# A change to a kernel

A Trainium2 kernel in raw Bass. Each change is traced through the code before it is run; then its result is given, and at the end why.

## The inputs

From the reference program:

~~~python
kernel_name = 'mk_conv_preact_d2_conv_nchw32_r2_93db34'
~~~

The reference program's inputs, by name, type and shape:

~~~text
x: float32 [8, 32, 256, 256]
L0_conv_finsler_params: float32 [32, 6]
L1_conv_proj_w: float32 [32, 32, 1, 1]
L1_conv_proj_b: float32 [32]
L1_conv_dw_w: float32 [32, 1, 3, 3]
L1_conv_dw_b: float32 [32]
L1_conv_bn_g: float32 [32]
L1_conv_bn_b: float32 [32]
L1_conv_off_w: float32 [2, 32, 1, 1]
~~~

## The kernel

This version passes the check below. Parts that the changes do not touch are left out, as marked.

~~~python
from contextlib import ExitStack
import concourse.bass as bass
import numpy as np
from concourse import mybir
F32 = mybir.dt.float32
ALU = mybir.AluOpType
ACT = mybir.ActivationFunctionType
DVE_ONLY = [mybir.EngineType.DVE]
ACT_ONLY = [mybir.EngineType.Activation]
PE_ONLY = [mybir.EngineType.PE]
POOL_ONLY = [mybir.EngineType.Pool]
SP_ONLY = [mybir.EngineType.SP]
P = 128
CH = 32
IMG = P // CH
H = W = 256
GROUPS = 8 // IMG
R = 5
KS = 2 * R + 1
WR = 16
WIN = H // WR
NWIN = GROUPS * WIN
UR, UC = WR + 2 * R, W + 2 * R
CR = 8
CPW = WR // CR
NEG = -1e30
EPS = 1e-5
ALPHA = 0.65
EXPO = 2.0 * ALPHA / (2.0 * ALPHA - 1.0)
# ... lines 30 to 35 stand in the diff
CHAINS = ((0, "left"), (1, "right"), (2, "right"), (3, "right"), (4, "right"), (5, "right"))
NPOOL, NDMA = 16, 16
CLAMPED = (1, 5, 9, 12, 16, 20)
# ... lines 39 to 64 left out
def shape_constants():
# ... lines 66 to 74 left out
    rows = np.stack(basis + [radial]).astype(np.float32).reshape(1, 7 * KS * KS)
    p = np.arange(P)
    ident = np.eye(P, dtype=np.float32)
    pair_mean = (p[:, None] // 2 == p[None, :] // 2).astype(np.float32) * np.float32(0.5)
    channel_mean = (p[:, None] % CH == p[None, :] % CH).astype(np.float32) * np.float32(1.0 / IMG)
    same_image = (p[:, None] // CH == p[None, :] // CH).astype(np.float32)
    return np.repeat(rows, P, 0), np.stack([ident, pair_mean, channel_mean, same_image], 1).copy()
def build(nc, x, params, proj_w, basis_in, mats_in, out):
    x_pl = x.rearrange("b c h w -> (b c) (h w)")
    out_pl = out.rearrange("b c h w -> (b c) (h w)")
    x1_pl = nc.dram_tensor("x1_scratch", (GROUPS * P, H * W), F32, kind="Internal").ap()
    h_pl = nc.dram_tensor("h_scratch", (GROUPS * P, H * W), F32, kind="Internal").ap()
    with ExitStack() as ctx:
        def sb(name, shape):
            return ctx.enter_context(nc.sbuf_tensor(name, shape, F32))
        mats = sb("mats", [P, 4, P])
        par = sb("par", [P, COL_END])
        kt = sb("kt", [P, GROUPS, KS * KS])
        nkt = sb("nkt", [P, GROUPS, KS * KS])
        gap_r = sb("gap_r", [P, GROUPS, KS * KS])
        gap_l = sb("gap_l", [P, GROUPS, KS * KS])
        shift1 = sb("shift1", [P, NWIN + 1])
# ... lines 97 to 102 stand in the diff
        with ExitStack() as windows:
            u = [windows.enter_context(nc.sbuf_tensor(f"u{s}", [P, UR, UC], F32)) for s in range(2)]
            dx = [windows.enter_context(nc.sbuf_tensor(f"dx{s}", [P, UR, UC], F32)) for s in range(2)]
# ... lines 106 to 120 stand in the diff
def load_window(nc, sp, x_pl, u, outside, win_loaded, slot, w, g, top=False, bottom=False):
    split = R + WR if bottom else R
    for lo, hi in ((0, split), (split, UR)):
        if (top and lo == 0) or (bottom and lo > 0):
            rows = outside[:]
        else:
            rows = x_pl[g * P:(g + 1) * P, bass.ds((w * WR + (lo - R)) * W, (hi - lo) * W)] \
                .rearrange("p (r w) -> p r w", w=W)
        sp.dma_start(u[slot][:, lo:hi, R:R + W], rows).then_inc(win_loaded[slot], 16)
def difference(nc, u, dx, dx_ready, buf, piece):
# ... lines 131 to 137 stand in the diff
    TILES = H * W // TILE
    SUB = TILE // BANK
    with ExitStack() as ctx:
        xt = ctx.enter_context(nc.sbuf_tensor("xt", [P, SLOTS, TILE], F32))
        stats = ctx.enter_context(nc.sbuf_tensor("stats", [P, GROUPS, TILES * SUB * 6], F32))
        bas = ctx.enter_context(nc.sbuf_tensor("bas", [P, 7, KS * KS], F32))
# ... lines 144 to 149 stand in the diff
        step = ctx.enter_context(nc.semaphore("step"))
        angle_ready = ctx.enter_context(nc.semaphore("angle_ready"))
        exp_ready = ctx.enter_context(nc.semaphore("exp_ready"))
        pads_set = ctx.enter_context(nc.semaphore("pads_set1"))
        moments_ready = ctx.enter_context(nc.semaphore("moments_ready"))
        means_ready = ctx.enter_context(nc.semaphore("means_ready"))
        var_ready = ctx.enter_context(nc.semaphore("var_ready"))
        std_ready = ctx.enter_context(nc.semaphore("std_ready"))
        mv = small[:, 0:4].rearrange("p (g t) -> p g t", t=2)
# ... lines 159 to 161 left out
        nbias = small[:, 12:14]
        std = small[:, 18:20]
        gm = small[:, 14:18].rearrange("p (g t) -> p g t", t=2)
        with nc.Block() as block:
            @block.sync
            def _(sp):
                sp.dma_start(bas[:].rearrange("p k n -> p (k n)"), basis_in).then_inc(consts_loaded, 16)
                sp.dma_start(par[:], params).then_inc(consts_loaded, 16)
                sp.dma_start(mats[:], mats_in).then_inc(consts_loaded, 16)
                for g in range(GROUPS):
# ... lines 172 to 177 left out
                    with nc.Fori(1, TILES // SLOTS, engines=SP_ONLY) as i:
                        for s in range(SLOTS):
                            sp.wait_ge(tile_used, i * SLOTS + (g * TILES + s + 1 - SLOTS))
# ... lines 181 to 186 stand in the diff
            @block.gpsimd
            def _(pool):
                pool.wait_ge(pads_set, 1)
# ... lines 190 to 193 left out
            def _(dve):
                steps = [0]
                def link(ins):
# ... lines 197 to 202 stand in the diff
                    nc.vector.memset(dx[s][:, :, UC - 1:UC], 0.0)
                nc.vector.memset(outside[:], NEG).then_inc(pads_set, 1)
                link(nc.vector.memset(eps[:], EPS))
# ... lines 206 to 211 left out
                nc.vector.sem_inc(angle_ready, 1)
# ... lines 213 to 216 left out
                for g in range(GROUPS):
                    with nc.Fori(0, TILES // SLOTS, engines=DVE_ONLY) as i:
                        for s in range(SLOTS):
                            dve.wait_ge(tile_loaded[s], i * 16 + (g * (TILES // SLOTS) + 1) * 16)
                            for j in range(SUB):
                                at = i * (SLOTS * SUB * 6) + (s * SUB + j) * 6
                                last = nc.vector.bn_stats(stats[:, g, bass.ds(at, 6)],
                                                          xt[:, s, j * BANK:(j + 1) * BANK])
                            last.then_inc(tile_used, 1)
# ... lines 226 to 230 left out
                nc.vector.tensor_copy(mom[:, :, 0], mv[:, :, 0]).then_inc(moments_ready, 1)
# ... lines 232 to 240 left out
                for g in range(GROUPS):
                    link(nc.vector.tensor_scalar(kt[:, g, :], ang[:], std[:, g:g + 1], None, ALU.mult))
                    link(nc.vector.tensor_scalar(nkt[:, g, :], kt[:, g, :], -1.0, None, ALU.mult))
                    link(nc.vector.tensor_tensor(gap_r[:, g, 0:n - 1], kt[:, g, 0:n - 1], kt[:, g, 1:n], ALU.subtract))
                    link(nc.vector.tensor_tensor(gap_l[:, g, 1:n], kt[:, g, 1:n], kt[:, g, 0:n - 1], ALU.subtract))
# ... lines 246 to 251 stand in the diff
            def _(act):
                act.wait_ge(angle_ready, 1)
# ... lines 254 to 256 left out
                nc.scalar.activation(std, var, ACT.Sqrt, bias=eps[:, 0:1]).then_inc(std_ready, 1)
            @block.tensor
            def _(pe):
                pe.wait_ge(moments_ready, 1)
# ... lines 261 to 266 stand in the diff
    GROUP_PIECES = len(FIRST_PIECES) + (WIN - 1) * len(NEXT_PIECES)
    D_TURNS = POOL_ORDER.count("d")
# ... lines 269 to 275 left out
    HR = CR // 2
# ... lines 277 to 290 left out
    with ExitStack() as ctx:
        def sb(name, shape):
            return ctx.enter_context(nc.sbuf_tensor(name, shape, F32))
        def sem(name):
            return ctx.enter_context(nc.semaphore(name))
# ... lines 296 to 302 left out
        pads_set = sem("pads_set")
# ... lines 304 to 337 left out
        with nc.Block() as block:
# ... lines 339 to 527 left out
            def _(dve):
# ... lines 529 to 572 left out
                def join(c, s, k):
                    dve.wait_ge(a_done, at(c, NA, NA))
                    for h in range(2):
                        dve.wait_ge(chain_taken[h], at(c, NCHAIN, NCHAIN))
                    nc.vector.tensor_tensor(acc_a[:], acc_a[:], acc_b[:], ALU.max).then_inc(merged, 1)
                    dve.wait_ge(x1_squared, c + 1)
                    dve.wait_ge(merged, at(c, 1, 1))
                    passed(dve, dve_turns)
                    top = k * CR + R
                    nc.vector.scalar_tensor_tensor(out=x1[:], in0=acc_a[:], scalar=rstd[:, g:g + 1],
                                                   in1=u[s][:, top:top + CR, R:R + W], op0=ALU.mult, op1=ALU.add,
                                                   accum_out=sums1[:, 0, bass.ds(c + 1, 1)]).then_inc(joined, 1)
                for g in range(GROUPS):
                    with nc.Fori(0, WIN // 2, engines=DVE_ONLY, hint_back_edge=True) as i:
                        for s in range(2):
                            for k in range(CPW):
# ... lines 589 to 592 left out
                                for kind, j in numbered(DVE_ORDER):
                                    if kind in "01":
                                        merge_chain(c, int(kind), j)
# ... lines 596 to 614 stand in the diff
        tap_b = sb("tap_b", [P, WR, W])
        zero = sb("zero", [P, 1])
# ... lines 617 to 624 stand in the diff
        mom = sb("mom", [P, 2, GROUPS])
        gm = sb("gm2", [P, 2, GROUPS])
        var = sb("var2", [P, GROUPS])
        std = sb("std2", [P, GROUPS])
# ... lines 629 to 645 stand in the diff
        taps_ready = sem("taps_ready")
        h_chain = sem("h_chain")
        act_taps = sem("act_taps")
        pool_adds = sem("pool_adds")
        h_stored = [sem(f"h_stored{s}") for s in range(2)]
        h_summed = sem("h_summed")
        obar_ready = sem("obar_ready")
        hbar_ready = sem("hbar_ready")
        CHAIN = 9 - TAPS_PE - TAPS_ACT
        HALVES = 2
        HALF_ROWS = WR // HALVES
        ADDS = 2 * HALVES
# ... lines 658 to 663 stand in the diff
                def load(n):
                    g, w = divmod(n, WIN)
                    top, bottom = w == 0, w == WIN - 1
                    lo, rows = (1, HR - 1) if top else (0, HR - 1 if bottom else HR)
                    first = w * (WR * W) + (0 if top else -W)
                    sp.dma_start(xs[n % 2][:, lo:lo + rows, :],
                                 x1_pl[g * P:(g + 1) * P, first:first + rows * W]
# ... lines 671 to 684 stand in the diff
                for s in range(2):
                    sp.wait_ge(h_stored[s], (NWIN // 2) * 16)
            @block.tensor
            def _(pe):
# ... lines 689 to 698 stand in the diff
                pe.wait_ge(obar_ready, 1)
                nc.tensor.matmul(hp[1][:, 0, 0:GROUPS], channel_mean, obar[:], start=True, stop=True) \
                    .then_inc(hbar_ready, 1)
# ... lines 702 to 719 stand in the diff
                    part = n * PARTS + q
                    pe.wait_ge(evacuated, n * NPROJ + (q + 3))
                    if part >= 3:
                        pe.wait_ge(h_chain, steps_done[part - 3, CHAIN - 1])
                    for r in range(0, QR, 2):
                        for t in range(TAPS_PE):
                            ty, tx = divmod(t, 3)
                            top = q * QR + r + ty
                            last = nc.tensor.matmul(hp[part % 3][:, r:r + 2, :], diag[:, t, :],
                                                    o[n % 3][:, top:top + 2, tx:tx + W],
                                                    start=(t == 0), stop=(t == TAPS_PE - 1))
# ... lines 731 to 736 stand in the diff
                    taps(n, 1)
                    project(n, 5)
                    if n + 1 < NWIN:
# ... lines 740 to 747 left out
            @block.scalar
            def _(act):
# ... lines 750 to 762 stand in the diff
                    at = 2 if e == 0 else 0
                    act.wait_ge(projected, n * NPROJ + (e + 1))
# ... lines 765 to 771 stand in the diff
                    act.wait_ge(evacuated, n * NPROJ + (4, NPROJ)[half])
                    if which == 0:
                        if n >= 2:
                            act.wait_ge(pool_adds, (n - 2) * ADDS + (2 * half + 2))
                            act.wait_ge(h_summed, (n - 2) * 2 + 2)
                        dst = tap_a[n % 2]
                    else:
                        if n >= 1:
                            act.wait_ge(pool_adds, (n - 1) * ADDS + (2 * half + 1))
                        dst = tap_b
                    t = 9 - TAPS_ACT + which
                    ty, tx = divmod(t, 3)
                    lo = half * HALF_ROWS
                    nc.scalar.activation(dst[:, lo:lo + HALF_ROWS, :],
# ... lines 786 to 793 stand in the diff
                        sum_h(n - 2, 0)
                    evacuate(n, 5)
                    if n + 1 < NWIN:
# ... lines 797 to 803 left out
                    tap(n, 0, 1)
                    if n + 1 < NWIN:
# ... lines 806 to 814 stand in the diff
                for n in range(NWIN):
                    for half in range(HALVES):
                        rows = slice(half * HALF_ROWS, (half + 1) * HALF_ROWS)
                        pool.wait_ge(act_taps, n * (2 * HALVES) + 2 * half + 2)
                        nc.gpsimd.tensor_tensor(tap_a[n % 2][:, rows, :], tap_a[n % 2][:, rows, :], tap_b[:, rows, :],
                                                ALU.add).then_inc(pool_adds, 1)
                        pool.wait_ge(pool_adds, n * ADDS + 2 * half + 1)
                        pool.wait_ge(h_chain, steps_done[n * PARTS + 2 * half + 1, CHAIN - 1])
                        nc.gpsimd.tensor_tensor(h[n % 2][:, rows, :], h[n % 2][:, rows, :], tap_a[n % 2][:, rows, :],
                                                ALU.add).then_inc(pool_adds, 1)
            @block.vector
            def _(dve):
                steps = [0]
                def link(ins):
# ... lines 829 to 835 stand in the diff
                link(nc.vector.tensor_scalar(mom[:], mom[:], 1.0 / (H * W), None, ALU.mult))
                nc.vector.tensor_tensor(mom[:, 0, :], mom[:, 0, :], shift1[:, 1:NWIN + 1:WIN], ALU.add) \
# ... lines 838 to 850 left out
                link(nc.vector.tensor_tensor(ybar[:, 0, :], ybar[:, 0, :], conv_in[:, :, 0], ALU.mult))
                link(nc.vector.tensor_tensor(gm[:, 0, :], gm[:, 0, :], shift1[:, 1:NWIN + 1:WIN], ALU.subtract))
# ... lines 853 to 874 stand in the diff
                    link(nc.vector.tensor_scalar(evac[:, 1, :, lo:hi], evac[:, 1, :, lo:hi], cb[:, g:g + 1], None,
# ... lines 876 to 882 stand in the diff
                    ty, tx = divmod(t, 3)
                    out = hp[part % 3][:]
# ... lines 885 to 888 left out
                    if k == CHAIN - 1:
                        out = h[n % 2][:, q * QR:(q + 1) * QR, :]
                        if q == 0 and n >= 2:
                            dve.wait_ge(h_stored[n % 2], (n // 2) * 16)
                            dve.wait_ge(h_summed, n * 2 - 2)
                    nc.vector.scalar_tensor_tensor(
                        out=out, in0=o[n % 3][:, q * QR + ty:(q + 1) * QR + ty, tx:tx + W],
                        scalar=par[:, COL_DW + t:COL_DW + t + 1],
# ... lines 897 to 916 stand in the diff
        dd = [sb(f"dd{s}", [P, VR, W]) for s in range(2)]
        dh = [sb(f"dh{s}", [P, VR, W]) for s in range(2)]
# ... lines 919 to 927 stand in the diff
        tx = [ctx.enter_context(nc.psum_tensor(f"tx{s}", [P, PR, W], F32)) for s in range(2)]
        ty = [ctx.enter_context(nc.psum_tensor(f"ty{s}", [P, PR, W], F32)) for s in range(2)]
        step = sem("step3")
        moments_ready = sem("moments_ready3")
        means_ready = sem("means_ready3")
# ... lines 933 to 940 stand in the diff
        off_y = sem("off_y")
        tanh_x = sem("tanh_x")
        tanh_y = sem("tanh_y")
        diffs = sem("diffs")
        hor_ready = sem("hor_ready")
        x_scaled = sem("x_scaled")
        f_ready = sem("f_ready")
        w_ready = sem("w_ready")
        z_added = sem("z_added")
        res_ready = sem("res_ready")
        stored = [sem(f"stored{s}") for s in range(2)]
        act_turns, sp_turns = sem("act_turns3"), sem("sp_turns3")
        NPART = 2 * NALL
        HOR0, XSC0, F0, W0, D0, R0 = 3, 3, 3, 1, 6, 4
        with nc.Block() as block:
# ... lines 956 to 978 stand in the diff
                        if n > 0:
                            sp.wait_ge(z_added, 2 * n)
                        load_x(n + XS - 1)
                    if n + 3 < NALL:
                        sp.wait_ge(ge_ready, n + 2)
                        load_h(n + 3)
                    sp.wait_ge(res_ready, R0 + 2 * n + 2)
                    sp.dma_start(out_pl[g * P:(g + 1) * P, w * (VR * W):(w + 1) * (VR * W)],
                                 res[n % 2][:].rearrange("p r w -> p (r w)")).then_inc(stored[n % 2], 16)
                for s in range(XS):
                    sp.wait_ge(xw_loaded[s], (NALL // XS) * 16)
                for s in range(2):
                    sp.wait_ge(hw_loaded[s], (NALL // 2) * 16)
                    sp.wait_ge(stored[s], (NALL // 2 + 1) * 16)
            @block.tensor
            def _(pe):
                def offset_x(n, s, p):
                    pe.wait_ge(ge_ready, n + 1)
                    pe.wait_ge(f_ready, n * 2 + (p - 1 + F0))
                    for r in range(0, PR, 2):
                        last = nc.tensor.matmul(tx[p][:, r:r + 2, :], off[:, 1, :],
# ... lines 1000 to 1041 left out
            def _(act):
                def make_y(n, s, loads):
                    act.wait_ge(xw_loaded[s % XS], loads * 16)
                    act.wait_ge(diffs, n * 3 + (D0 - 3))
                    passed(act, act_turns)
                    for k, (lo, hi) in enumerate(((0, VR), (VR, VR + 1))):
                        nc.scalar.activation(y[s % 2][:, lo:hi, 0:W], xw[s % XS][:, lo:hi, :], ACT.Identity,
                                             bias=tab[:, 2 * k + 1, bass.ds(n, 1)],
                                             scale=tab[:, 2 * k, bass.ds(n, 1)]).then_inc(y_ready, 1)
                def make_ge(n, s, loads):
                    act.wait_ge(hw_loaded[s % 2], loads * 16)
                    act.wait_ge(off_y, n * 2 - 2)
                    nc.scalar.activation(ge[s % 2][:], hw[s % 2][:], ACT.Gelu, bias=bn[:, 3:4], scale=bn[:, 2:3]) \
                        .then_inc(ge_ready, 1)
# ... lines 1056 to 1061 left out
                def window(n, s, ge_loads, y_loads, ahead=3):
# ... lines 1063 to 1070 left out
                        make_tanh_x(n + 2, 0)
                    if ahead > 0:
# ... lines 1073 to 1080 stand in the diff
                        .then_inc(ge_ready, 1)
                    make_tanh_x(0, s)
# ... lines 1083 to 1088 left out
                with nc.Fori(0, NALL // XS - 1, engines=ACT_ONLY) as i:
                    for s in range(XS):
                        window(i * XS + s, s, i * 2 + (s // 2 + 2), i + ((s + 3) // XS + 1))
                for n in range(NALL - XS, NALL):
                    window(n, n % XS, n // 2 + 2, (n + 3) // XS + 1, NALL - 1 - n)
# ... lines 1094 to 1099 stand in the diff
                        pool.wait_ge(y_ready, n * 2 + 2)
                        pool.wait_ge(hor_ready, n * 2 + (HOR0 - 2))
                        nc.gpsimd.tensor_tensor(dh[s][:], y[s][:, 0:VR, 1:W + 1], y[s][:, 0:VR, 0:W],
                                                ALU.subtract).then_inc(diffs, 1)
                        pool.wait_ge(f_ready, n * 2 + (F0 - 2))
# ... lines 1105 to 1107 left out
                        pool.wait_ge(x_scaled, n * 2 + (XSC0 - 2))
# ... lines 1109 to 1111 left out
            def _(dve):
                steps = [0]
                def link(ins):
                    steps[0] += 1
                    ins.then_inc(step, 1)
# ... lines 1117 to 1126 stand in the diff
                link(nc.vector.tensor_copy(cm[:], ty[0][:, 0, 0:2]))
                link(nc.vector.tensor_tensor(bn[:, 0:1], cm[:, 0:1], cm[:, 0:1], ALU.mult))
# ... lines 1129 to 1131 left out
                link(nc.vector.tensor_tensor(bn[:, 2:3], bn[:, 2:3], par[:, COL_BG:COL_BG + 1], ALU.mult))
                link(nc.vector.tensor_tensor(cm[:, 0:1], cm[:, 0:1], h_shift[:], ALU.subtract))
                link(nc.vector.tensor_tensor(cm[:, 0:1], cm[:, 0:1], par[:, COL_DB:COL_DB + 1], ALU.add))
# ... lines 1135 to 1160 stand in the diff
                    if p == 0:
                        dve.wait_ge(diffs, n * 3 + (D0 + 1))
                    dve.wait_ge(tanh_x, n * 2 + (p + 1))
                    dve.wait_ge(res_ready, n * 2 + (p - 3 + R0))
                    nc.vector.scalar_tensor_tensor(out=hor[2 * s + p][:], in0=tx[p][:], scalar=1.0,
                                                   in1=dh[s][:, rows, :],
                                                   op0=ALU.add, op1=ALU.mult).then_inc(hor_ready, 1)
                def mixed(n, s, p):
                    rows = slice(p * PR, (p + 1) * PR)
                    if p == 0:
                        dve.wait_ge(diffs, n * 3 + (D0 + 3))
                    dve.wait_ge(hor_ready, n * 2 + (p + 1 + HOR0))
                    nc.vector.scalar_tensor_tensor(out=tx[p][:], in0=tx[p][:], scalar=1.0, in1=dd[s][:, rows, :],
                                                   op0=ALU.add, op1=ALU.mult).then_inc(x_scaled, 1)
                def slope(n, s, p):
                    rows = slice(p * PR, (p + 1) * PR)
                    dve.wait_ge(x_scaled, n * 2 + (p + 1 + XSC0))
                    dve.wait_ge(w_ready, n * 2 + (p - 1 + W0))
                    nc.vector.scalar_tensor_tensor(out=f[p][:], in0=tx[p][:], scalar=0.5,
                                                   in1=dv[s][:, rows, 0:W],
                                                   op0=ALU.mult, op1=ALU.add).then_inc(f_ready, 1)
# ... lines 1182 to 1225 left out
    params = np.concatenate([c.reshape(CH, -1) for c in columns], axis=1)
    basis, mats = shape_constants()
# ... lines 1228 to 1240 left out
~~~

## The check

Each version is built for the chip and then run in the instruction-level simulator with its race detector on. The run must end, and the outputs must be finite and agree with the reference within bounds. A version can fail by a data race, a semaphore race, a deadlock, NaN or inf, wrong values, a read of memory that it has not written, or a refusal by the build. The simulator fills memory that was never written with NaN and refuses most reads of bytes that still belong to an earlier tile.

## Change 1, to the kernel above

~~~diff
--- before.py
+++ after.py
@@ -30,6 +30,7 @@
 NU = (2.0 * ALPHA - 1.0) * (2.0 * ALPHA) ** (-EXPO)
 BANK = 512
 TAPS_PE, TAPS_ACT = 2, 2
+TAB_COLS = GROUPS * (H // 8) + 2
 COL_FP, COL_PB, COL_DW, COL_DB, COL_BG, COL_BB, COL_OFF, COL_END = 0, 6, 7, 16, 17, 18, 19, 21
 def passed(engine, turns):
     engine.sem_inc(turns, 1)
@@ -97,6 +98,11 @@
         sums1 = sb("sums1", [P, 2, NWIN * CPW + 1])
         eps = sb("eps", [P, 1])
         small = sb("small", [P, 64])
+        wbd = sb("wbd", [P, P])
+        wt = sb("wt", [P, P])
+        off = sb("off", [P, 2, P])
+        zdiag = sb("zdiag", [P, GROUPS, P])
+        tab = sb("tab", [P, 6, TAB_COLS])
         ident = mats[:, 0, :]
         pair_mean = mats[:, 1, :]
         rstd, nbias = small[:, 10:12], small[:, 12:14]
@@ -106,15 +112,20 @@
             outside = windows.enter_context(nc.sbuf_tensor("outside", [P, R, W], F32))
             win_loaded = [windows.enter_context(nc.semaphore(f"win_loaded{s}")) for s in range(2)]
             dx_ready = windows.enter_context(nc.semaphore("dx_ready"))
-            stats_and_tables(nc, x_pl, params, basis_in, mats_in, mats, par, kt, nkt, gap_r, gap_l,
+            stats_and_tables(nc, x_pl, params, proj_w, basis_in, mats_in, mats, par, wbd, wt, kt, nkt, gap_r, gap_l,
                              shift1, eps, small, pair_mean, u, dx, outside, win_loaded, dx_ready)
             dilation(nc, x_pl, x1_pl, ident, kt, nkt, gap_r, gap_l, rstd, shift1, sums1,
                      u, dx, outside, win_loaded, dx_ready)
         conv_in = sb("conv_in", [P, GROUPS, 2])
         h_shift = sb("h_shift", [P, 1])
         h_sums = sb("h_sums", [P, 2, NWIN + 1])
-        convolution(nc, x1_pl, h_pl, proj_w, mats, par, shift1, sums1, eps, conv_in, h_shift, h_sums)
-        resample(nc, x1_pl, h_pl, out_pl, mats, par, eps, nbias, conv_in, h_shift, h_sums)
+        both = [sb(f"both{s}", [P, (WR + 2) * W]) for s in range(2)]
+        hw_loaded = [ctx.enter_context(nc.semaphore(f"hw_loaded{s}")) for s in range(2)]
+        xw_loaded = [ctx.enter_context(nc.semaphore(f"xw_loaded{s}")) for s in range(4)]
+        convolution(nc, x1_pl, h_pl, mats, par, wt, shift1, sums1, eps, nbias, conv_in, h_shift, h_sums,
+                    off, zdiag, tab, both, hw_loaded, xw_loaded)
+        resample(nc, x1_pl, h_pl, out_pl, mats, par, eps, h_shift, h_sums, off, zdiag, tab,
+                 both, hw_loaded, xw_loaded)
     return nc
 FIRST_PIECES = ((0, 4), (4, 8), (8, 12), (12, 16), (16, 20), (20, 24), (24, UR))
 NEXT_PIECES = ((10, 14), (14, 18), (18, 22), (22, UR))
@@ -131,7 +142,7 @@
     lo, hi = piece
     nc.gpsimd.tensor_tensor(dx[buf][:, lo:hi, 0:UC - 1], u[buf][:, lo:hi, 1:UC],
                             u[buf][:, lo:hi, 0:UC - 1], ALU.subtract).then_inc(dx_ready, 1)
-def stats_and_tables(nc, x_pl, params, basis_in, mats_in, mats, par, kt, nkt, gap_r, gap_l,
+def stats_and_tables(nc, x_pl, params, proj_w, basis_in, mats_in, mats, par, wbd, wt, kt, nkt, gap_r, gap_l,
                      shift1, eps, small, pair_mean, u, dx, outside, win_loaded, dx_ready):
     TILE = 4096
     SLOTS = 4
@@ -144,6 +155,9 @@
         ang = ctx.enter_context(nc.sbuf_tensor("ang", [P, KS * KS], F32))
         pstat = ctx.enter_context(nc.psum_tensor("pstat", [P, BANK], F32))
         consts_loaded = ctx.enter_context(nc.semaphore("consts_loaded"))
+        blocks_zero = ctx.enter_context(nc.semaphore("blocks_zero"))
+        proj_loaded = ctx.enter_context(nc.semaphore("proj_loaded"))
+        turned = ctx.enter_context(nc.semaphore("turned"))
         tile_loaded = [ctx.enter_context(nc.semaphore(f"tile_loaded{s}")) for s in range(SLOTS)]
         tile_used = ctx.enter_context(nc.semaphore("tile_used"))
         sp_turns = ctx.enter_context(nc.semaphore("sp_turns1"))
@@ -181,6 +195,9 @@
                             passed(sp, sp_turns)
                             sp.dma_start(xt[:, s, :], src[:, bass.ds(i * (SLOTS * TILE) + s * TILE, TILE)]) \
                                 .then_inc(tile_loaded[s], 16)
+                sp.wait_ge(blocks_zero, 1)
+                for b in range(IMG):
+                    sp.dma_start(wbd[b * CH:(b + 1) * CH, b * CH:(b + 1) * CH], proj_w).then_inc(proj_loaded, 16)
                 sp.wait_ge(pads_set, 1)
                 load_window(nc, sp, x_pl, u, outside, win_loaded, 0, 0, 0, top=True)
                 load_window(nc, sp, x_pl, u, outside, win_loaded, 1, 1, 0)
@@ -197,6 +214,7 @@
                     steps[0] += 1
                     ins.then_inc(step, 1)
                     dve.wait_ge(step, steps[0])
+                nc.vector.memset(wbd[:], 0.0).then_inc(blocks_zero, 1)
                 for s in range(2):
                     nc.vector.memset(u[s][:, :, 0:R], NEG)
                     nc.vector.memset(u[s][:, :, R + W:UC], NEG)
@@ -246,6 +264,9 @@
                 link(nc.vector.memset(shift1[:], 1.0))
                 for g in range(GROUPS):
                     lo = g * WIN
+                    if g == 0:
+                        dve.wait_ge(turned, 1)
+                        link(nc.vector.tensor_copy(wt[:], pstat[:, P:2 * P]))
                     link(nc.vector.tensor_scalar(shift1[:, lo + 1:lo + WIN + 1], shift1[:, lo + 1:lo + WIN + 1],
                                                  nbias[:, g:g + 1], gm[:, g, 0:1], ALU.mult, ALU.subtract))
             @block.scalar
@@ -261,6 +282,8 @@
                 pe.wait_ge(consts_loaded, 48)
                 nc.tensor.matmul(pstat[:, 0:4], pair_mean, small[:, 4:8], start=True, stop=True) \
                     .then_inc(means_ready, 1)
+                pe.wait_ge(proj_loaded, IMG * 16)
+                nc.tensor.matmul(pstat[:, P:2 * P], wbd[:], mats[:, 0, :], start=True, stop=True).then_inc(turned, 1)
 def dilation(nc, x_pl, x1_pl, ident, kt, nkt, gap_r, gap_l, rstd, shift1, sums1,
              u, dx, outside, win_loaded, dx_ready):
     SHARED = 2 * R
@@ -596,19 +619,35 @@
                                     else:
                                         merge(c, s, k, kind, j)
                                 join(c, s, k)
-def convolution(nc, x1_pl, h_pl, proj_w, mats, par, shift1, sums1, eps, conv_in, h_shift, h_sums):
+def load_resampled(sp, x1_pl, h_pl, hw, xw, hw_loaded, xw_loaded, n, what):
+    g, w = divmod(n, H // 8)
+    if what == "x":
+        rows = 8 if w == H // 8 - 1 else 9
+        sp.dma_start(xw[n % 4][:, 0:rows, :],
+                     x1_pl[g * P:(g + 1) * P, w * (8 * W):(w * 8 + rows) * W]
+                     .rearrange("p (r w) -> p r w", w=W)).then_inc(xw_loaded[n % 4], 16)
+    else:
+        sp.dma_start(hw[n % 2][:], h_pl[g * P:(g + 1) * P, w * (8 * W):(w + 1) * (8 * W)]
+                     .rearrange("p (r w) -> p r w", w=W)).then_inc(hw_loaded[n % 2], 16)
+def resample_inputs(both):
+    hw = [x[:, 0:8 * W].rearrange("p (r w) -> p r w", w=W) for x in both]
+    xw = [x[:, 8 * W:17 * W].rearrange("p (r w) -> p r w", w=W) for x in both]
+    return hw, xw
+def convolution(nc, x1_pl, h_pl, mats, par, wt, shift1, sums1, eps, nbias, conv_in, h_shift, h_sums,
+                off, zdiag, tab, both, hw_loaded, xw_loaded):
     HR = WR + 2
     QR = 4
     PARTS = WR // QR
     rows_of = [(0, 1)] + [(1 + q * QR, 1 + (q + 1) * QR) for q in range(PARTS)] + [(HR - 1, HR)]
     NPROJ = len(rows_of)
-    ident, pair_mean, channel_mean = (mats[:, m, :] for m in range(3))
+    ident, pair_mean, channel_mean, same_image = (mats[:, m, :] for m in range(4))
+    NV = H // 8
     with ExitStack() as ctx:
         def sb(name, shape):
             return ctx.enter_context(nc.sbuf_tensor(name, shape, F32))
         def sem(name):
             return ctx.enter_context(nc.semaphore(name))
-        xs = [sb(f"xs{s}", [P, HR, W]) for s in range(2)]
+        xs = [x[:].rearrange("p (r w) -> p r w", w=W) for x in both]
         o = [sb(f"o{s}", [P, HR, W + 2]) for s in range(3)]
         h = [sb(f"h{s}", [P, WR, W]) for s in range(2)]
         tap_a = [sb(f"tap_a{s}", [P, WR, W]) for s in range(2)]
@@ -617,8 +656,6 @@
         ybar = sb("ybar", [P, 2, GROUPS])
         obar = sb("obar", [P, GROUPS])
         wsum = sb("wsum", [P, 1])
-        wbd = sb("wbd", [P, P])
-        wt = sb("wt", [P, P])
         wg = sb("wg", [P, GROUPS, P])
         diag = sb("diag", [P, TAPS_PE, P])
         evac = sb("evac", [P, 2, 3, NWIN])
@@ -629,17 +666,15 @@
         cb = sb("cb", [P, GROUPS])
         pp = ctx.enter_context(nc.psum_tensor("pp", [P, QR, W], F32))
         hp = [ctx.enter_context(nc.psum_tensor(f"hp{s}", [P, QR, W], F32)) for s in range(3)]
-        blocks_zero = sem("blocks_zero")
-        proj_loaded = sem("proj_loaded")
         step = sem("step2")
         sums_ready = sem("sums_ready")
         means_ready = sem("means_ready2")
         var_ready = sem("var_ready2")
         std_ready = sem("std_ready2")
         bias_ready = sem("bias_ready")
-        wt_ready = sem("wt_ready")
         pt_ready = sem("pt_ready")
         tables_ready = sem("tables_ready")
+        late_tables = sem("late_tables")
         xs_loaded = [sem(f"xs_loaded{s}") for s in range(2)]
         projected = sem("projected")
         evacuated = sem("evacuated")
@@ -658,6 +693,8 @@
         at_step = sorted(((part, k) for part in range(NWIN * PARTS) for k in range(CHAIN)),
                          key=lambda x: x[0] * CHAIN + 2 * x[1])
         steps_done = {x: count + 1 for count, x in enumerate(at_step)}
+        def part_of(n, e):
+            return hp[e - 1 if e == 1 else e] if n == 0 and e in (1, 2) else pp
         with nc.Block() as block:
             @block.sync
             def _(sp):
@@ -671,14 +708,18 @@
                                  .rearrange("p (r w) -> p r w", w=W)).then_inc(xs_loaded[n % 2], 16)
                 load(0)
                 load(1)
-                sp.wait_ge(blocks_zero, 1)
-                for b in range(IMG):
-                    sp.dma_start(wbd[b * CH:(b + 1) * CH, b * CH:(b + 1) * CH], proj_w).then_inc(proj_loaded, 16)
                 for n in range(NWIN):
                     g, w = divmod(n, WIN)
                     if n + 2 < NWIN:
                         sp.wait_ge(projected, n * NPROJ + NPROJ)
                         load(n + 2)
+                    else:
+                        first = n + 2 - NWIN
+                        hw, xw = resample_inputs(both)
+                        sp.wait_ge(projected, n * NPROJ + NPROJ)
+                        sp.wait_ge(h_stored[0], (NWIN // 2 - 1) * 16)
+                        load_resampled(sp, x1_pl, h_pl, hw, xw, hw_loaded, xw_loaded, first, "x")
+                        load_resampled(sp, x1_pl, h_pl, hw, xw, hw_loaded, xw_loaded, first, "h")
                     sp.wait_ge(pool_adds, n * ADDS + ADDS)
                     sp.dma_start(h_pl[g * P:(g + 1) * P, w * (WR * W):(w + 1) * (WR * W)],
                                  h[n % 2][:].rearrange("p r w -> p (r w)")).then_inc(h_stored[n % 2], 16)
@@ -689,10 +730,6 @@
                 pe.wait_ge(sums_ready, 1)
                 nc.tensor.matmul(hp[0][:, 0, 0:4], pair_mean, mom[:].rearrange("p t g -> p (t g)"),
                                  start=True, stop=True).then_inc(means_ready, 1)
-                pe.wait_ge(proj_loaded, IMG * 16)
-                nc.tensor.matmul(pp[:, 0, 0:P], wbd[:], ident, start=True, stop=True) \
-                    .then_inc(pt_ready, 1)
-                pe.wait_ge(wt_ready, 1)
                 pe.wait_ge(bias_ready, 1)
                 nc.tensor.matmul(pp[:, 2, 0:2 * GROUPS], wt[:], ybar[:].rearrange("p t g -> p (t g)"),
                                  start=True, stop=True).then_inc(pt_ready, 1)
@@ -702,18 +739,20 @@
                 pe.wait_ge(tables_ready, 1)
                 def project(n, e):
                     lo, hi = rows_of[e]
-                    at = 2 if e == 0 else 0
+                    at, dst = 2 if e == 0 else 0, part_of(n, e)
                     if e == 1:
                         pe.wait_ge(xs_loaded[n % 2], (n // 2) * 16 + 16)
                     if e == 0:
                         pe.wait_ge(xs_loaded[n % 2], (n // 2) * 16 + 16)
                         if n > 0:
                             pe.wait_ge(evacuated, n * NPROJ - 1)
-                    else:
+                    elif n == 0 and e == 3:
+                        pe.wait_ge(evacuated, 1)
+                    elif n > 0 or e > 3:
                         pe.wait_ge(evacuated, n * NPROJ + e)
                     for r in range(lo, hi, 2):
                         top = min(r + 2, hi)
-                        last = nc.tensor.matmul(pp[:, at + r - lo:at + top - lo, :], wg[:, n // WIN, :],
+                        last = nc.tensor.matmul(dst[:, at + r - lo:at + top - lo, :], wg[:, n // WIN, :],
                                                 xs[n % 2][:, r:top, :], start=True, stop=True)
                     last.then_inc(projected, 1)
                 def taps(n, q):
@@ -731,6 +770,7 @@
                     last.then_inc(taps_ready, 1)
                 for e in range(4):
                     project(0, e)
+                pe.wait_ge(late_tables, 1)
                 for n in range(NWIN):
                     taps(n, 0)
                     project(n, 4)
@@ -750,13 +790,15 @@
                 act.wait_ge(var_ready, 1)
                 nc.scalar.activation(std[:], var[:], ACT.Sqrt, bias=eps[:, 0:1]).then_inc(std_ready, 1)
                 act.wait_ge(tables_ready, 1)
-                def sum_h(n, which):
-                    act.wait_ge(pool_adds, n * ADDS + ADDS)
+                def sum_h(n, which, rows=slice(0, WR), to=None, adds=ADDS):
+                    to = n + 1 if to is None else to
+                    act.wait_ge(pool_adds, n * ADDS + adds)
                     if which > 0:
-                        act.wait_ge(h_summed, n * 2 + which)
-                    nc.scalar.activation(tap_a[n % 2][:], h[n % 2][:], (ACT.Identity, ACT.Square)[which],
-                                         bias=h_shift[:, 0:1],
-                                         accum_out=h_sums[:, which, n + 1:n + 2]).then_inc(h_summed, 1)
+                        act.wait_ge(h_summed, sums_taken[0])
+                    sums_taken[0] += 1
+                    nc.scalar.activation(tap_a[n % 2][:, rows, :], h[n % 2][:, rows, :],
+                                         (ACT.Identity, ACT.Square)[which], bias=h_shift[:, 0:1],
+                                         accum_out=h_sums[:, which, to:to + 1]).then_inc(h_summed, 1)
                 def evacuate(n, e):
                     lo, hi = rows_of[e]
                     kind = 0 if e == 0 else 2 if e == NPROJ - 1 else 1
@@ -765,7 +807,7 @@
                     if e == 0 and n >= 3:
                         act.wait_ge(h_chain, steps_done[(n - 3) * PARTS + PARTS - 1, CHAIN - 1])
                         act.wait_ge(act_taps, (n - 2) * (2 * HALVES))
-                    nc.scalar.activation(o[n % 3][:, lo:hi, 1:W + 1], pp[:, at:at + hi - lo, :], ACT.Identity,
+                    nc.scalar.activation(o[n % 3][:, lo:hi, 1:W + 1], part_of(n, e)[:, at:at + hi - lo, :], ACT.Identity,
                                          bias=evac[:, 1, kind, n:n + 1],
                                          scale=evac[:, 0, kind, n:n + 1]).then_inc(evacuated, 1)
                 def tap(n, half, which):
@@ -786,8 +828,10 @@
                                          o[n % 3][:, lo + ty:lo + ty + HALF_ROWS, tx:tx + W], ACT.Identity,
                                          bias=zero[:, 0:1],
                                          scale=par[:, COL_DW + t:COL_DW + t + 1]).then_inc(act_taps, 1)
+                sums_taken = [0]
                 for e in range(4):
                     evacuate(0, e)
+                act.wait_ge(late_tables, 1)
                 for n in range(NWIN):
                     evacuate(n, 4)
                     if n >= 2:
@@ -806,9 +850,11 @@
                         evacuate(n + 1, 3)
                     tap(n, 1, 0)
                     tap(n, 1, 1)
-                for n in (NWIN - 2, NWIN - 1):
+                for which in range(2):
+                    sum_h(NWIN - 2, which)
+                for half, to in enumerate((0, NWIN)):
                     for which in range(2):
-                        sum_h(n, which)
+                        sum_h(NWIN - 1, which, slice(half * HALF_ROWS, (half + 1) * HALF_ROWS), to, 2 * half + 2)
             @block.gpsimd
             def _(pool):
                 pool.wait_ge(tables_ready, 1)
@@ -829,7 +875,6 @@
                     steps[0] += 1
                     ins.then_inc(step, 1)
                     dve.wait_ge(step, steps[0])
-                nc.vector.memset(wbd[:], 0.0).then_inc(blocks_zero, 1)
                 view = sums1[:, :, 1:].rearrange("p t (g c) -> p t g c", g=GROUPS)
                 for t in range(2):
                     link(nc.vector.tensor_reduce(mom[:, t, :], view[:, t, :, :], mybir.AxisListType.X, ALU.add))
@@ -853,22 +898,13 @@
                 link(nc.vector.scalar_tensor_tensor(out=conv_in[:, :, 1], in0=gm[:, 0, :], scalar=-1.0,
                                                     in1=conv_in[:, :, 0], op0=ALU.mult, op1=ALU.mult))
                 nc.vector.tensor_copy(ybar[:, 1, :], conv_in[:, :, 1]).then_inc(bias_ready, 1)
+                for g in range(GROUPS):
+                    link(nc.vector.tensor_scalar(wg[:, g, :], wt[:], conv_in[:, g, 0:1], None, ALU.mult))
                 dve.wait_ge(pt_ready, 1)
-                nc.vector.tensor_copy(wt[:], pp[:, 0, 0:P]).then_inc(wt_ready, 1)
-                for g in range(GROUPS):
-                    link(nc.vector.tensor_scalar(wg[:, g, :], pp[:, 0, 0:P], conv_in[:, g, 0:1], None, ALU.mult))
-                for t in range(TAPS_PE):
-                    link(nc.vector.tensor_scalar(diag[:, t, :], ident, par[:, COL_DW + t:COL_DW + t + 1],
-                                                 None, ALU.mult))
-                dve.wait_ge(pt_ready, 2)
                 link(nc.vector.tensor_scalar(cb[:], pp[:, 2, GROUPS:2 * GROUPS], par[:, COL_PB:COL_PB + 1],
                                              None, ALU.add))
-                nc.vector.tensor_scalar(obar[:], pp[:, 2, 0:GROUPS], par[:, COL_PB:COL_PB + 1], None,
-                                        ALU.add).then_inc(obar_ready, 1)
-                link(nc.vector.tensor_reduce(wsum[:], par[:, COL_DW:COL_DW + 9], mybir.AxisListType.X, ALU.add))
-                dve.wait_ge(hbar_ready, 1)
-                link(nc.vector.tensor_reduce(h_shift[:], hp[1][:, 0, 0:GROUPS], mybir.AxisListType.X, ALU.add))
-                link(nc.vector.tensor_scalar(h_shift[:], h_shift[:], wsum[:, 0:1], -1.0 / GROUPS, ALU.mult, ALU.mult))
+                link(nc.vector.tensor_scalar(obar[:], pp[:, 2, 0:GROUPS], par[:, COL_PB:COL_PB + 1], None, ALU.add))
+                nc.vector.sem_inc(obar_ready, 1)
                 link(nc.vector.memset(evac[:], 1.0))
                 for g in range(GROUPS):
                     lo, hi = g * WIN, (g + 1) * WIN
@@ -876,7 +912,31 @@
                                                  ALU.mult))
                     for kind, w in ((0, lo), (2, hi - 1)):
                         link(nc.vector.memset(evac[:, :, kind, w:w + 1], 0.0))
-                nc.vector.memset(cb[:], 0.0).then_inc(tables_ready, 1)
+                nc.vector.sem_inc(tables_ready, 1)
+                for t in range(TAPS_PE):
+                    link(nc.vector.tensor_scalar(diag[:, t, :], ident, par[:, COL_DW + t:COL_DW + t + 1],
+                                                 None, ALU.mult))
+                link(nc.vector.tensor_reduce(wsum[:], par[:, COL_DW:COL_DW + 9], mybir.AxisListType.X, ALU.add))
+                dve.wait_ge(hbar_ready, 1)
+                link(nc.vector.tensor_reduce(h_shift[:], hp[1][:, 0, 0:GROUPS], mybir.AxisListType.X, ALU.add))
+                link(nc.vector.tensor_scalar(h_shift[:], h_shift[:], wsum[:, 0:1], -1.0 / GROUPS, ALU.mult, ALU.mult))
+                nc.vector.sem_inc(late_tables, 1)
+                for t in range(2):
+                    link(nc.vector.tensor_scalar(off[:, t, :], same_image,
+                                                 par[:, COL_OFF + t:COL_OFF + t + 1], None, ALU.mult))
+                link(nc.vector.memset(tab[:], 1.0))
+                for g in range(GROUPS):
+                    lo, hi = g * NV, (g + 1) * NV + 2 * (g == GROUPS - 1)
+                    for t in range(2):
+                        for row in (t, 2 + t):
+                            link(nc.vector.tensor_scalar(tab[:, row, lo:hi], tab[:, row, lo:hi],
+                                                         conv_in[:, g, t:t + 1], 0.5, ALU.mult, ALU.mult))
+                    link(nc.vector.tensor_scalar(tab[:, 4, lo:hi], tab[:, 4, lo:hi],
+                                                 conv_in[:, g, 0:1], None, ALU.add))
+                    link(nc.vector.tensor_scalar(tab[:, 5, lo:hi], tab[:, 5, lo:hi],
+                                                 conv_in[:, g, 1:2], nbias[:, g:g + 1], ALU.mult, ALU.add))
+                    link(nc.vector.tensor_scalar(zdiag[:, g, :], ident, tab[:, 4, lo:lo + 1], None, ALU.mult))
+                    link(nc.vector.memset(tab[:, 2:4, lo + NV - 1:lo + NV], 0.0))
                 def tap_step(part, k):
                     n, q = divmod(part, PARTS)
                     t = TAPS_PE + k
@@ -897,20 +957,21 @@
                         in1=hp[part % 3][:], op0=ALU.mult, op1=ALU.add).then_inc(h_chain, 1)
                 for part, k in at_step:
                     tap_step(part, k)
-def resample(nc, x1_pl, h_pl, out_pl, mats, par, eps, nbias, conv_in, h_shift, h_sums):
+def resample(nc, x1_pl, h_pl, out_pl, mats, par, eps, h_shift, h_sums, off, zdiag, tab,
+             both, hw_loaded, xw_loaded):
     VR = 8
     NV = H // VR
     NALL = GROUPS * NV
     PR = 4
     XS = 4
-    ident, channel_mean, same_image = mats[:, 0, :], mats[:, 2, :], mats[:, 3, :]
+    channel_mean = mats[:, 2, :]
     with ExitStack() as ctx:
         def sb(name, shape):
             return ctx.enter_context(nc.sbuf_tensor(name, shape, F32))
         def sem(name):
             return ctx.enter_context(nc.semaphore(name))
-        hw = [sb(f"hw{s}", [P, VR, W]) for s in range(2)]
-        xw = [sb(f"xw{s}", [P, VR + 1, W]) for s in range(XS)]
+        hw, xw = resample_inputs(both)
+        xw = xw + [sb(f"xw{s}", [P, VR + 1, W])[:] for s in range(2, XS)]
         y = [sb(f"y{s}", [P, VR + 1, W + 2])[:, :, 0:W + 1] for s in range(2)]
         ge = [sb(f"ge{s}", [P, VR, W]) for s in range(2)]
         dv = [sb(f"dv{s}", [P, VR, W + 1]) for s in range(2)]
@@ -919,9 +980,6 @@
         f = [sb(f"f{p}", [P, PR, W]) for p in range(2)]
         hor = [sb(f"hor{k}", [P, PR, W]) for k in range(4)]
         res = [sb(f"res{s}", [P, VR, W]) for s in range(2)]
-        off = sb("off", [P, 2, P])
-        zdiag = sb("zdiag", [P, GROUPS, P])
-        tab = sb("tab", [P, 6, NALL + 2])
         mv = sb("mv3", [P, 2])
         cm = sb("cm3", [P, 2])
         bn = sb("bn3", [P, 4])
@@ -933,8 +991,7 @@
         var_ready = sem("var_ready3")
         std_ready = sem("std_ready3")
         tables_ready = sem("tables_ready3")
-        hw_loaded = [sem(f"hw_loaded{s}") for s in range(2)]
-        xw_loaded = [sem(f"xw_loaded{s}") for s in range(XS)]
+        pads_set = sem("pads_set3")
         y_ready = sem("y_ready")
         ge_ready = sem("ge_ready")
         off_x = sem("off_x")
@@ -956,23 +1013,14 @@
             @block.sync
             def _(sp):
                 def load_x(n):
-                    g, w = divmod(n, NV)
-                    rows = VR if w == NV - 1 else VR + 1
-                    sp.dma_start(xw[n % XS][:, 0:rows, :].rearrange("p r w -> p (r w)"),
-                                 x1_pl[g * P:(g + 1) * P, w * (VR * W):(w * VR + rows) * W]) \
-                        .then_inc(xw_loaded[n % XS], 16)
+                    load_resampled(sp, x1_pl, h_pl, hw, xw, hw_loaded, xw_loaded, n, "x")
                 def load_h(n):
-                    g, w = divmod(n, NV)
-                    sp.dma_start(hw[n % 2][:].rearrange("p r w -> p (r w)"),
-                                 h_pl[g * P:(g + 1) * P, w * (VR * W):(w + 1) * (VR * W)]) \
-                        .then_inc(hw_loaded[n % 2], 16)
+                    load_resampled(sp, x1_pl, h_pl, hw, xw, hw_loaded, xw_loaded, n, "h")
                 sp.sem_inc(stored[0], 16)
                 sp.sem_inc(stored[1], 16)
-                for n in range(XS - 1):
-                    load_x(n)
-                    if n == 2:
-                        sp.wait_ge(ge_ready, 1)
-                    load_h(n)
+                load_x(2)
+                sp.wait_ge(ge_ready, 1)
+                load_h(2)
                 for n in range(NALL):
                     g, w = divmod(n, NV)
                     if n + XS - 1 < NALL:
@@ -1073,8 +1121,8 @@
                         make_tanh_y(n + 1, 1)
                 act.wait_ge(var_ready, 1)
                 nc.scalar.activation(bn[:, 1:2], bn[:, 0:1], ACT.Sqrt, bias=eps[:, 0:1]).then_inc(std_ready, 1)
+                make_y(0, 0, 1)
                 act.wait_ge(tables_ready, 1)
-                make_y(0, 0, 1)
                 for s in range(2):
                     act.wait_ge(hw_loaded[s], 16)
                     nc.scalar.activation(ge[s][:], hw[s][:], ACT.Gelu, bias=bn[:, 3:4], scale=bn[:, 2:3]) \
@@ -1094,6 +1142,7 @@
             @block.gpsimd
             def _(pool):
                 pool.sem_inc(diffs, D0)
+                pool.wait_ge(pads_set, 1)
                 with nc.Fori(0, NALL // 2, engines=POOL_ONLY) as i:
                     for s in range(2):
                         n = i * 2 + s
@@ -1117,10 +1166,15 @@
                     dve.wait_ge(step, steps[0])
                 for s in range(2):
                     nc.vector.memset(y[s][:, :, W:W + 1], 0.0)
-                    nc.vector.memset(dv[s][:, :, W:W + 1], 0.0)
-                link(nc.vector.memset(tab[:], 1.0))
+                    pads = nc.vector.memset(dv[s][:, :, W:W + 1], 0.0)
+                pads.then_inc(pads_set, 1)
+                dve.sem_inc(hor_ready, HOR0)
+                dve.sem_inc(x_scaled, XSC0)
+                dve.sem_inc(f_ready, F0)
+                dve.sem_inc(w_ready, W0)
+                dve.sem_inc(res_ready, R0)
                 for t in range(2):
-                    link(nc.vector.tensor_reduce(mv[:, t:t + 1], h_sums[:, t, 1:], mybir.AxisListType.X, ALU.add))
+                    link(nc.vector.tensor_reduce(mv[:, t:t + 1], h_sums[:, t, :], mybir.AxisListType.X, ALU.add))
                 nc.vector.tensor_scalar(mv[:], mv[:], 1.0 / (GROUPS * H * W), None, ALU.mult) \
                     .then_inc(moments_ready, 1)
                 dve.wait_ge(means_ready, 1)
@@ -1135,26 +1189,6 @@
                 link(nc.vector.tensor_tensor(cm[:, 0:1], par[:, COL_DB:COL_DB + 1], cm[:, 0:1], ALU.subtract))
                 link(nc.vector.scalar_tensor_tensor(out=bn[:, 3:4], in0=cm[:, 0:1], scalar=bn[:, 2:3],
                                                     in1=par[:, COL_BB:COL_BB + 1], op0=ALU.mult, op1=ALU.add))
-                for t in range(2):
-                    link(nc.vector.tensor_scalar(off[:, t, :], same_image,
-                                                 par[:, COL_OFF + t:COL_OFF + t + 1], None, ALU.mult))
-                for g in range(GROUPS):
-                    lo, hi = g * NV, (g + 1) * NV + 2 * (g == GROUPS - 1)
-                    for t in range(2):
-                        for row in (t, 2 + t):
-                            link(nc.vector.tensor_scalar(tab[:, row, lo:hi], tab[:, row, lo:hi],
-                                                         conv_in[:, g, t:t + 1], 0.5, ALU.mult, ALU.mult))
-                    link(nc.vector.tensor_scalar(tab[:, 4, lo:hi], tab[:, 4, lo:hi],
-                                                 conv_in[:, g, 0:1], None, ALU.add))
-                    link(nc.vector.tensor_scalar(tab[:, 5, lo:hi], tab[:, 5, lo:hi],
-                                                 conv_in[:, g, 1:2], nbias[:, g:g + 1], ALU.mult, ALU.add))
-                    link(nc.vector.tensor_scalar(zdiag[:, g, :], ident, tab[:, 4, lo:lo + 1], None, ALU.mult))
-                    link(nc.vector.memset(tab[:, 2:4, lo + NV - 1:lo + NV], 0.0))
-                dve.sem_inc(hor_ready, HOR0)
-                dve.sem_inc(x_scaled, XSC0)
-                dve.sem_inc(f_ready, F0)
-                dve.sem_inc(w_ready, W0)
-                dve.sem_inc(res_ready, R0)
                 nc.vector.memset(cm[:], 0.0).then_inc(tables_ready, 1)
                 def across(n, s, p):
                     rows = slice(p * PR, (p + 1) * PR)
~~~

### Trace

1. Hunks in order.
- `TAB_COLS` = 2*32+2 = 66; `wbd`, `wt`, `off`, `zdiag`, `tab` become kernel-long SBUF.
- `both[2]`, `hw_loaded`, `xw_loaded` span convolution and resample.
- Stats block: semaphores `blocks_zero`, `proj_loaded`, `turned`; four DMAs into `wbd`; a DVE memset; a PE matmul into `pstat[:, P:2 * P]`; a DVE copy to `wt`.
- Convolution: `xs` are views of `both`; the `wt` turn is removed; windows 0 and 1 of resample are prefetched; `part_of` sends projections 1 and 2 of window 0 to `hp[0]`, `hp[2]`; `late_tables`; `sum_h` split for the last window; tables for resample are made here.
- Resample: loads 0 and 1 removed; `pads_set3`; presets earlier; `make_y(0,0,1)` before `tables_ready`; `h_sums[:, t, :]`.

2. Space, stats phase, bytes per partition. `u`, `dx`: 4*26*266*4 = 110656. `outside` 5120. `xt` 65536. `stats` 2*16*8*6*4 = 12288. `bas` 3388, `ang` 484, `mats` 2048, `par` 84, four kernel tables 3872, `shift1` 132, `sums1` 520, `eps` 4, `small` 256. Sum 204388. New: 512+512+1024+1024+1584 = 4656, giving 209044. The limit is about 212,800, so about 3,800 remain, more than 32-byte rounding of some twenty tensors. Convolution is about 189 KB and resample about 192 KB. Space fits. The dilation's own buffers are left out.

3. `wbd`: DVE memset increments `blocks_zero`; SP waits 1, sends four DMAs, PE waits `IMG * 16` = 64, all of them. `mats` is covered by `consts_loaded` 48. The product is `wbd.T @ I`, the old value. The DVE waits `turned` before copying, and the block's end precedes the convolution. Data flow into `wt` holds.

4. Which bank does the new matmul use? `pstat` is `[P, BANK]`, 512 fp32, exactly one 2 KiB bank. The first matmul writes `pstat[:, 0:4]` and increments `means_ready`; the second writes `pstat[:, P:2 * P]` of that bank, on all four quadrants. What stands between them is only `pe.wait_ge(proj_loaded, IMG * 16)`. Who reads columns 0:4? The reading line is in left-out lines 232 to 240, but `means_ready` has no other purpose, PE cannot read PSUM, and `gm` (four columns of `small`) feeds the later printed DVE line. So a vector or scalar engine reads that bank after `means_ready`.

5. Can the DMA wait act as an order by accident? SP issues the `wbd` DMAs after issuing the last `xt` loads, not after DVE has used them. DVE still has `bn_stats` over four 4096-wide tiles, aggregation and the moments before `moments_ready`. A DMA costs about 2 us, so `proj_loaded` is normally 64 already when PE gets there. Then matmul 2 follows matmul 1 directly, while the reader of columns 0:4 starts on `means_ready`. No wait makes PE hold for that read; `turned` orders only the later copy. The Trainium skill's PSUM page says a TensorE write and a VectorE or ScalarE read in one bank and quadrant collide even on disjoint columns, with an error and wrong data. The replaced code kept its two products in rows 0 and 2 of `pp`, in different banks. This is an unordered same-bank pair.

6. `part_of`: e=0 goes to `pp` row 2, e=1 to `hp[0]`, e=2 to `hp[2]`, e=3 to `pp` after `evacuated` 1. `hp[1]` is left for the `obar` product, read by DVE before `late_tables`. Taps of part 0 wait `evacuated` 3, and `hp[0]` is drained at 2. Part 2 waits 5. The DVE reads of `pp` row 2 precede `tables_ready` through `link`. No overlap here.

7. Removed waits: `wt_ready` is replaced by the previous block, `pt_ready` now counts 1 and is waited at 1. `diag` and `h_shift` precede `late_tables`; PE waits it before `taps`, ACT before any `sum_h`. PE issues the `hbar_ready` matmul before waiting `tables_ready`, so there is no cycle.

8. Prefetch: n=30 waits `projected` 186, so PE has finished reading `both[0]`; n=31 waits 192 for `both[1]`. `h_stored[0]` >= 240 needs 15 stores of even windows 0..28, exactly those issued; rows 0..15 of `h` are window 0. Views 0:2048 and 2048:4352 fit in 4608. In resample `load_h(2)` waits `ge_ready` 1, and loads 0 and 1 supply the first 16 of both `hw_loaded` semaphores and of `xw_loaded[0]` and `xw_loaded[1]`. The totals at the end agree.

9. Sums: `sum_h` for 0..30 writes columns 1..31; the split last window writes 0 and 32, so all 33 columns are written. Half 0 waits `pool_adds` 31*4+2 = 126, after pool has finished `h` rows 0:8. Pool's second half touches rows 8:16 only. `sums_taken` before each squared pass gives 1, 3, ..., 61, 63, 65, consistent with the old formula up to n=30.

10. Resample start: `make_y(0,0,1)` needs `xw_loaded[0]` 16, `diffs` 3 (preset 6) and `tab`, written in the previous block. Its columns 0:W miss the pad column. Pool waits `pads_set`, on the last of four FIFO DVE memsets. `ge_ready` still follows `tables_ready`, which holds the printed `offset_x`. PE's left-out lines are not judged.

11. Weighing: everything else closes by printed lines. The one open place is PE's `turned` matmul beside the read of `pstat[:, 0:4]` in one bank, which the usual timing makes overlap. Different columns leave the bytes apart, so only a bank-level check sees it. The forecast is a bank conflict in the first block; the remaining doubt lies in the hidden reader and how finely the check looks at banks.

Verdict before the run: it fails with a data race (chance of passing: 40 in 100).

### Result

The version failed with a data race.

~~~text
PsumBankConflict: PSUM bank conflict (core 0): DVE READ(pstat) and the earlier PE WRITE(pstat) both use PSUM bank 0, partitions 0-31, and nothing orders them: the earlier instruction is PE instruction #2 and engine DVE is only synchronized with PE instructions through #1.
Prior Instruction I-750 :  PE Matmult wait:S[proj_loaded]>=64 out=[dt.float32@pstat_set+128:[[512, 128], [1, 128]]] in=[dt.float32@mats_set:[[512, 128], [1, 128]], dt.float32@wbd_set:[[128, 128], [1, 128]]] start_tensor_calc=True stop_tensor_calc=True tile_size=(128, 128) tile_position=(0, 0)  update:S[turned]++1
Current Instruction I-702 : DVE TensorCopy wait:S[means_ready]>=1 out=[dt.float32@small_set+14:[[64, 128], [1, 4]]] in=[dt.float32@pstat_set:[[512, 128], [1, 4]]]  update:S[step]++1
~~~

## Trying a fix

Steps 4 and 5 found this: PE instruction #2, the `turned` matmul at `pstat_set+128`, shares bank 0 with DVE's I-702, synchronized only through #1. The repair must order or separate them; a second bank removes the conflict without a hidden line. The convolution's printed bank reuses are ordered.

~~~diff
--- before.py
+++ after.py
@@ -155,4 +155,5 @@
         ang = ctx.enter_context(nc.sbuf_tensor("ang", [P, KS * KS], F32))
         pstat = ctx.enter_context(nc.psum_tensor("pstat", [P, BANK], F32))
+        pturn = ctx.enter_context(nc.psum_tensor("pturn", [P, BANK], F32))
         consts_loaded = ctx.enter_context(nc.semaphore("consts_loaded"))
         blocks_zero = ctx.enter_context(nc.semaphore("blocks_zero"))
@@ -267,5 +268,5 @@
                     if g == 0:
                         dve.wait_ge(turned, 1)
-                        link(nc.vector.tensor_copy(wt[:], pstat[:, P:2 * P]))
+                        link(nc.vector.tensor_copy(wt[:], pturn[:, 0:P]))
                     link(nc.vector.tensor_scalar(shift1[:, lo + 1:lo + WIN + 1], shift1[:, lo + 1:lo + WIN + 1],
                                                  nbias[:, g:g + 1], gm[:, g, 0:1], ALU.mult, ALU.subtract))
@@ -284,5 +285,5 @@
                     .then_inc(means_ready, 1)
                 pe.wait_ge(proj_loaded, IMG * 16)
-                nc.tensor.matmul(pstat[:, P:2 * P], wbd[:], mats[:, 0, :], start=True, stop=True).then_inc(turned, 1)
+                nc.tensor.matmul(pturn[:, 0:P], wbd[:], mats[:, 0, :], start=True, stop=True).then_inc(turned, 1)
 def dilation(nc, x_pl, x1_pl, ident, kt, nkt, gap_r, gap_l, rstd, shift1, sums1,
              u, dx, outside, win_loaded, dx_ready):
~~~

`pturn` fills a bank of its own, so the matmul and I-702 no longer meet, and `turned` orders the copy into `wt`. Two banks of eight fit, no SBUF is added and no count changes. The first stop may have hidden a later fault, in the prefetch, the split sums or the earlier `make_y`, whose neighbours are partly left out; the printed counts close, so a pass is likely. Chance of passing: 80 in 100.

The patched version passed the check.

The pass confirms that moving the product to `pturn` removes the reported conflict, and the finished run bears out that the change's later parts hold under the check; the patched version was not run on a chip. The patch cures the fault: no order is added, so matmul and means read may still overlap, in different banks. It gives up one more PSUM bank during the first block. No printed line elsewhere needs the same repair.

## Why change 1 failed

The rule is the one that step 5 took from the Trainium skill's PSUM page: two engines in one bank and quadrant need an order, even on disjoint columns. Before the change the printed weight turn ran in the convolution's `pp`, after the first block had ended, so it could not meet the means read. By that page a chip whose accesses overlapped in time would raise `PSUM_COLLISION` and mostly return wrong read data.

The trace in hindsight. The forecast was right. Steps 4 and 5 decided it; step 4 inferred the hidden reader, and the message confirms a DVE copy. Step 2's "= 12288" is false: 2\*16\*8\*6\*4 = 6144, so the sum is 198244, with the additions 202900, and about 9,900 remain, not about 3,800. Step 8's "exactly those issued" holds at n=30; at n=31 window 30's store is issued too, harmlessly. Step 11's "everything else closes by printed lines" is false, since step 2 left out dilation's buffers and step 10 PE's resample lines. The patched version keeps all of that code, which settles those doubts for the check.

To carry over. When a matmul is added to a PSUM bank that another engine also reads or writes, look for a wait that orders the two accesses, or for a separate bank or 32-partition quadrant; disjoint columns of one bank and quadrant are not enough.
